# A change to a kernel

A Trainium2 kernel in raw Bass for eight cores. Each change is traced through the code before it is run; then its result is given, and at the end why.

## The inputs

From the reference program:

~~~python
kernel_name = 'mk_macaron_d2_jaxref_r8_055f7f'
~~~

The reference program's inputs, by name, type and shape, before any split over the cores:

~~~text
L0_attn_x: float32 [4, 512, 128]
L0_attn_w_qkv: float32 [128, 384]
L0_attn_w_proj: float32 [128, 128]
L0_attn_b_proj: float32 [128]
L0_ffn_g1: float32 [128]
L0_ffn_Wq: float32 [128, 128]
L0_ffn_Wdkv: float32 [128, 64]
L0_ffn_Wuk: float32 [64, 128]
L0_ffn_Wuv: float32 [64, 128]
L0_ffn_Wo: float32 [128, 128]
L0_ffn_g2: float32 [128]
L0_ffn_gate_w: float32 [128, 8]
L0_ffn_w1: float32 [8, 128, 256]
L0_ffn_w2: float32 [8, 256, 128]
L1_attn_ln1_g: float32 [4, 128]
L1_attn_ln1_b: float32 [4, 128]
L1_attn_Wq: float32 [4, 128, 256]
L1_attn_bq: float32 [4, 256]
L1_attn_Wk: float32 [4, 128, 256]
L1_attn_bk: float32 [4, 256]
L1_attn_w_g: float32 [4, 256, 1]
L1_attn_Wp: float32 [4, 256, 256]
L1_attn_bp: float32 [4, 256]
L1_attn_Wf: float32 [4, 256, 128]
L1_attn_bf: float32 [4, 128]
L1_attn_ln2_g: float32 [4, 128]
L1_attn_ln2_b: float32 [4, 128]
L1_attn_W1: float32 [4, 128, 512]
L1_attn_b1: float32 [4, 512]
L1_attn_W2: float32 [4, 512, 128]
L1_attn_b2: float32 [4, 128]
L1_ffn_Wr: float32 [8, 128]
L1_ffn_Wqkv: float32 [8, 128, 384]
L1_ffn_Wo: float32 [8, 128, 128]
~~~

## The kernel

This version passes the check below. Parts that the changes do not touch are left out, as marked.

~~~python
from contextlib import ExitStack
import numpy as np
import concourse.bass as bass
from concourse import mybir
P = 128
BATCHES = 4
CORES = 8
B = 1
N = 512
D = 128
NT = N // P
TILES = B * NT
H = 16
HD = D // H
QUADS = H // 4
SLOT = 64
KEY_BUFS = 5
QUERY_BUFS = 3
EXPERTS = 8
EXP_DIM = 256
DEPTH = 4
ADIM = 256
HID = 512
MEXP = 8
MK = 64
ROT = 64
NEG = -1.0e30
ALU = mybir.AluOpType
ACT = mybir.ActivationFunctionType
F32 = mybir.dt.float32
BF16 = mybir.dt.bfloat16
AX = mybir.AxisListType
class Signal:
    def __init__(self, sem, per):
        self.sem, self.per = sem, per
    def __call__(self, b, k):
        return b * self.per + k
class Chain:
    def __init__(self, eng, sem):
        self.eng, self.sem, self.n = eng, sem, 0
    def __call__(self, ins):
        ins.then_inc(self.sem, 1)
        self.n += 1
    def wait(self):
        self.eng.wait_ge(self.sem, self.n)
    def wait_apart(self, go):
        self.wait()
        self.eng.sem_inc(go, 1)
class Semaphores:
    def __init__(self, nc, ctx):
        self.nc, self.taken = nc, []
        ctx.callback(self.give_back)
    def __call__(self, name):
        self.taken.append(self.nc.alloc_semaphore(name))
        return self.taken[-1]
    def give_back(self):
        self.nc.clear_and_free_semaphores(self.taken)
        self.nc.all_engine_barrier()
class Kernel:
    pass
def keep_clock(pe, k, bank, n):
    for _ in range(n):
        pe.matmul(bank[:, :], k.identb[:, :], k.blank[:, :], start=True, stop=True)
def load_table(act, k, function):
    act.activation(k.unread[:, :], k.ident[:, 0:1], function)
def open_buffers(nc, ctx, k):
    def sb(name, shape, dt=F32):
        return ctx.enter_context(nc.sbuf_tensor(name, shape, dt))
    k.x = sb("x", [P, TILES, D])
# ... lines 70 to 77 stand in the diff
    k.w_mla = sb("w_mla", [P, 3 * D])
    k.w_mla_out = sb("w_mla_out", [P, D])
    k.w_att = sb("w_att", [P, 3 * D])
    k.w_att_out = sb("w_att_out", [P, D])
    k.b_att = sb("b_att", [P, D])
    k.w1 = sb("expert_w1", [P, EXPERTS, EXP_DIM])
    k.w2 = sb("expert_w2", [P, EXPERTS, EXP_DIM // P, D])
    k.gate_w = sb("gate_w", [P, EXPERTS])
    k.g2 = sb("g2", [P, 1])
    k.router_rows = sb("router_rows", [MEXP, P])
    k.w_qkv = sb("mosa_w_qkv", [P, MEXP, 3 * D])
    k.w_rot = sb("mosa_w_rot", [P, MEXP, 2, ROT])
    k.w_out = sb("mosa_w_out", [P, MEXP, D])
    k.rope = sb("rope", [P, NT, P])
    k.blank = sb("blank", [P, N], BF16)
    k.x_in, k.mla_in, k.mla_out_in, k.att_in = (ctx.enter_context(nc.semaphore(n)) for n in (
        "x_in", "mla_weights_in", "mla_out_weights_in", "att_weights_in"))
    k.experts_in = ctx.enter_context(nc.semaphore("experts_weights_in"))
    k.mosa_in = ctx.enter_context(nc.semaphore("mosa_weights_in"))
    k.rot_made = ctx.enter_context(nc.semaphore("rot_weights_made"))
    k.bank = [ctx.enter_context(nc.psum_tensor(f"bank{i}", [P, 512], F32)) for i in range(8)]
class Raw:
    pass
def open_raw(nc, ctx, k):
    def sb(name, shape):
        return ctx.enter_context(nc.sbuf_tensor(f"raw_{name}", shape, F32))
    w = k.raw = Raw()
    w.wdkv = sb("wdkv", [P, 64])
    w.wukv = sb("wukv", [64, 2 * D])
    w.wdkvT = sb("wdkvT", [64, P])
    w.wq = sb("wq", [P, D])
    w.g1 = sb("g1", [P, 1])
def open_attention(nc, ctx, k):
    def sb(name, shape, dt=F32):
        return ctx.enter_context(nc.sbuf_tensor(f"attn_{name}", shape, dt))
    k.q_parts = sb("q_parts", [P, NT, H, SLOT], BF16)
    k.k_parts = sb("k_parts", [P, NT, H, SLOT], BF16)
    k.v_ones = sb("v_ones", [P, NT, H, 32])
    k.kT = sb("kT", [P, KEY_BUFS, 2, N], BF16)
def setup(nc, k, a):
    w = k.raw
    with ExitStack() as ctx:
        take = Semaphores(nc, ctx)
        consts, ident_ok, blank_ok = take("consts_made"), take("ident_made"), take("blank_made")
        with nc.Block() as block:
            @block.sync
            def _(sp):
                sp.dma_start(w.wdkv[:, :], a["L0_ffn_Wdkv"]).then_inc(k.mla_in, 16)
                sp.dma_start(w.g1[:, :], a["L0_ffn_g1"].rearrange("(p o) -> p o", o=1)).then_inc(k.mla_in, 16)
                sp.dma_start(w.wq[:, :], a["L0_ffn_Wq"]).then_inc(k.mla_in, 16)
                sp.dma_start(w.wukv[:, 0:D], a["L0_ffn_Wuk"]).then_inc(k.mla_in, 16)
                sp.dma_start(w.wukv[:, D:2 * D], a["L0_ffn_Wuv"]).then_inc(k.mla_in, 16)
            @block.scalar
            def _(act):
                act.dma_start(k.x[:, :, :], a["L0_attn_x"].rearrange("b (t p) d -> p (b t) d", p=P)).then_inc(k.x_in, 16)
            @block.gpsimd
            def _(pool):
                pool.memset(k.ident[:, :], 0.0).then_inc(consts, 1)
# ... lines 136 to 145 stand in the diff
                pool.wait_ge(ident_ok, 3)
                pool.tensor_copy(k.identb[:, :], k.ident[:, :]).then_inc(blank_ok, 1)
                pool.memset(k.blank[:, :], 0.0).then_inc(blank_ok, 1)
                pool.memset(k.q_parts[:, :, :, 51:SLOT], 0.0)
            @block.vector
            def _(dve):
                dve.memset(k.kT[:, :, :, :], 0.0)
# ... lines 153 to 159 stand in the diff
                keep_clock(pe, k, k.bank[7], 3)
class MlaFold:
    def __init__(self, nc, ctx, k):
        self.k = k
        self.scaled, self.ps, self.evac, self.done, self.ones = (ctx.enter_context(nc.semaphore(n)) for n in (
            "mla_scaled", "mla_fold_ps", "mla_fold_evac", "mla_folded", "ones_made"))
    def load(self, sp, a):
        k = self.k
        sp.dma_start(k.w_mla_out[:, :], a["L0_ffn_Wo"]).then_inc(k.mla_out_in, 16)
        sp.dma_start(k.gate_w[:, :], a["L0_ffn_gate_w"]).then_inc(k.experts_in, 16)
        sp.dma_start(k.g2[:, :], a["L0_ffn_g2"].rearrange("(p o) -> p o", o=1)).then_inc(k.experts_in, 16)
        sp.dma_start(k.w1[:, :, :], a["L0_ffn_w1"].rearrange("e d h -> d e h")).then_inc(k.experts_in, 16)
        sp.dma_start(k.w2[:, :, :, :], a["L0_ffn_w2"].rearrange("e (c p) d -> p e c d", p=P)).then_inc(k.experts_in, 16)
        sp.dma_start(k.w_qkv_in[:, :], a["L0_attn_w_qkv"]).then_inc(k.att_in, 16)
        sp.dma_start(k.w_att_out[:, :], a["L0_attn_w_proj"]).then_inc(k.att_in, 16)
        sp.dma_start(k.b_att[:, :], a["L0_attn_b_proj"].partition_broadcast(P)).then_inc(k.att_in, 16)
        sp.dma_start(k.router_rows[:, :], a["L1_ffn_Wr"]).then_inc(k.mosa_in, 16)
        sp.dma_start(k.w_qkv[:, :, :], a["L1_ffn_Wqkv"].rearrange("e d j -> d e j")).then_inc(k.mosa_in, 16)
        sp.dma_start(k.w_out[:, :, :], a["L1_ffn_Wo"].rearrange("e d j -> d e j")).then_inc(k.mosa_in, 16)
        sp.dma_start(k.rope[:, :, :], a["rope"].rearrange("(t p) j -> p t j", p=P)).then_inc(k.mosa_in, 16)
    def pool(self, pool):
        v_ones = self.k.v_ones
        pool.memset(v_ones[:, :, :, :], 0.0).then_inc(self.ones, 1)
        pool.wait_ge(self.ones, 1)
        pool.memset(v_ones[:, :, :, HD:HD + 1], 1.0).then_inc(self.ones, 1)
    def dve_scale(self, dve):
        w = self.k.raw
        dve.wait_ge(self.k.mla_in, 16 * 5)
        dve.tensor_scalar(w.wdkv[:, :], w.wdkv[:, :], w.g1[:, 0:1], None, ALU.mult).then_inc(self.scaled, 1)
        dve.tensor_scalar(w.wq[:, :], w.wq[:, :], w.g1[:, 0:1], HD ** -0.5, ALU.mult, ALU.mult).then_inc(self.scaled, 1)
        dve.wait_ge(self.ps, 1)
        dve.tensor_copy(w.wdkvT[:, :], self.k.bank[6][0:64, 0:P]).then_inc(self.evac, 1)
    def dve_evacuate(self, dve):
        k = self.k
        dve.wait_ge(self.ps, 2)
        dve.tensor_copy(k.w_mla[:, 0:D], k.bank[4][:, 0:D]).then_inc(self.done, 1)
        dve.wait_ge(self.ps, 3)
        dve.tensor_copy(k.w_mla[:, D:3 * D], k.bank[3][:, 0:2 * D]).then_inc(self.done, 1)
    def pe(self, pe):
        k, w = self.k, self.k.raw
        keep_clock(pe, k, k.bank[5], 1)
        pe.wait_ge(self.scaled, 1)
        pe.matmul(k.bank[6][0:64, 0:P], w.wdkv[:, :], k.centre[:, :], start=True, stop=True).then_inc(self.ps, 1)
        pe.wait_ge(self.scaled, 2)
        pe.matmul(k.bank[4][:, 0:D], k.centre[:, :], w.wq[:, :], start=True, stop=True).then_inc(self.ps, 1)
        keep_clock(pe, k, k.bank[5], 1)
        pe.wait_ge(self.evac, 1)
        pe.matmul(k.bank[3][:, 0:2 * D], w.wdkvT[:, :], w.wukv[:, :], start=True, stop=True).then_inc(self.ps, 1)
        keep_clock(pe, k, k.bank[5], 1)
        pe.wait_ge(self.done, 2)
def attention(nc, k, name, causal, fold=None, a=None):
    with ExitStack() as ctx:
        take = Semaphores(nc, ctx)
        def sb(n, shape, dt=F32):
            return ctx.enter_context(nc.sbuf_tensor(f"{name}_{n}", shape, dt))
        def sem(n):
            return take(f"{name}_{n}")
        def signal(n, per):
            return Signal(sem(n), per)
        w_in, w_out = (k.w_mla, k.w_mla_out) if causal else (k.w_att, k.w_att_out)
        eps = 1e-5
        stats = sb("stats", [P, TILES, 6])
        mv = sb("mv", [P, TILES, 2])
        half2 = sb("half2", [P, 2, TILES])
        var = sb("var", [P, 2, TILES])
        scale = sb("scale", [P, 2, TILES])
        xT = sb("xT", [P, N])
        rest = sb("rest", [P, NT, 2, D])
        hi = sb("hi", [P, NT, 2, D], BF16)
# ... lines 229 to 235 stand in the diff
        probs = sb("probs", [P, 2, 4, NT * N])
        oT = sb("oT", [P, 2, N])
        rsum = sb("rsum", [P, 2, NT, 4])
        o = sb("o", [P, NT, D])
        oTn = sb("oTn", [P, N])
        bank = k.bank
        TQ = bank[0][:, 0:256].bitcast(BF16)
        TK = bank[0][:, 256:512].bitcast(BF16)
        S1 = [bank[1], bank[2], bank[7]]
        AV = bank[3]
        S2 = [bank[4], bank[5], bank[6]]
        X = bank[0]
        XT = [bank[7], bank[0]]
        QK, V = bank[1:5], bank[5]
        XQ = TQ
        END_O, END_T, END_P = (bank[4], bank[5]), (bank[6], bank[0]), (bank[1], bank[2])
        if causal:
            at = {0: 0, 1: 512, 3: 896, 2: 1024}
            rounds = [[(j, 0, 0)] for j in range(2)] + [[(j, 1, 0), (j, 3, 384)] for j in range(2)]
            rounds += [[(j, 2, 0)] for j in range(2)]
            key_order = (0, 1, 3, 2)
        else:
            at = {kt: 512 * kt for kt in range(NT)}
            rounds = [[(j, kt, 0)] for kt in range(NT) for j in range(2)]
            key_order = tuple(range(NT))
        R = len(rounds)
        PAIRS = H // 2
        def q_from(kt):
            return P * kt if causal else 0
        def keys(t):
            return P * (t + 1) if causal else N
        s_go, s_half, s_var, s_scale = sem("pool_go"), sem("half_set"), sem("var_done"), sem("scale_done")
        s_aggr, base_made = sem("aggr_done"), sem("base_made")
        xT_ps = signal("xT_ps", 2)
        xT_sb = signal("xT_sb", 2)
        qk_ps, v_ps = signal("qk_ps", NT), signal("v_ps", NT)
        hi_sb = signal("hi_sb", NT)
        v_sb = signal("v_sb", NT)
        rest_sb = signal("rest_sb", NT)
        s_stats = sem("stats_done")
        split = [sem("split_first"), sem("split_rest")]
        HEAD_GROUPS = (slice(0, 4), slice(4, H))
        parts_placed = [sem("parts_placed_first"), sem("parts_placed_rest")]
        turned_max = signal("turned_max", PAIRS)
        k_sb = signal("k_sb", PAIRS)
        max_ps = signal("max_ps", PAIRS * 2 * NT)
        max_read = signal("max_read", PAIRS * 2 * NT)
        max_part = signal("max_part", 3 * PAIRS)
        max_rows = signal("max_rows", PAIRS)
        turned_q = signal("turned_q", PAIRS)
        q_sb = signal("q_sb", PAIRS)
        score_ps = signal("score_ps", PAIRS * R)
        probs_sb = signal("probs_sb", PAIRS * R)
        av_ps = signal("av_ps", QUADS)
        av_sb = signal("av_sb", QUADS)
        turned_o = signal("turned_o", QUADS)
        sum_inv = signal("sum_inv", QUADS)
        o_sb = signal("o_sb", QUADS)
        oT_ps = signal("oT_ps", 1)
        oT_sb = signal("oT_sb", 1)
        proj_ps = signal("proj_ps", 1)
        timed, START = [], 13.8
        for p in range(PAIRS):
            first = 8 * p
            timed.append((max(first - 10.3, -2 + 4.5 * p), ("turn_max", p)))
            timed += [(max(first - 9.3, -1 + 4.5 * p) + 0.8 * i, ("turn_max_out", p, i)) for i in range(3)]
            timed += [(first + 2 * t + j, ("max", p, t, j)) for t in range(NT) for j in range(2)]
            timed += [(first + 7.1, ("max_rows", p)), (first + 10.9, ("turn_q", p)), (first + 11.9, ("turn_q_out", p))]
            timed += [(first + START + r * 8 / R, ("score", p, r)) for r in range(R)]
        for g in range(QUADS):
            last = 8 * (2 * g + 1) + START
            ends = [last + (r + 1) * 8 / R for kt in key_order
                    for r in range(R) if (1, kt) in [c[:2] for c in rounds[r]]]
            final = g == QUADS - 1
            timed += [(e + (1.5 if final else 2.3), ("av", g, kt)) for e, kt in zip(ends, key_order)]
            if not final:
                timed += [(ends[-1] + 3.7, ("av_out", g)), (ends[-1] + 6.3, ("o", g)), (ends[-1] + 7.5, ("o_out", g))]
        steps = [s for _, s in sorted(timed, key=lambda e: e[0])]
        steps = [("x_turned",), ("qkv",)] + steps + [("end",)]
        in_x = ("x_turned", "turn_max", "turn_q")
        def run(eng, does):
            last = None
            for s in steps:
                if s[0] in does:
                    does[s[0]](0, *s[1:], **({"x_was": last} if s[0] in in_x and does is PE_DOES else {}))
                if s[0] in in_x:
                    last = s
        PE_DOES = {}
        def wait_x_free(eng, x_was):
            if x_was is None:
                return
            kind, at = x_was[0], x_was[1:]
            if kind == "x_turned":
                eng.wait_ge(xT_sb.sem, 2)
            elif kind == "turn_max":
                eng.wait_ge(k_sb.sem, k_sb(0, at[0] + 1))
            elif kind == "turn_q":
                eng.wait_ge(q_sb.sem, at[0] + 1)
        with nc.Block() as block:
            @block.sync
            def _(sp):
                if fold:
                    fold.load(sp, a)
                else:
                    sp.nop()
            @block.gpsimd
            def _(pool):
                pool.memset(half2[:, :, :], -0.5).then_inc(s_half, 1)
                pool.wait_ge(s_half, 1)
                for i in range(2):
                    pool.wait_ge(s_var, i + 1)
                    own = slice(2 * i, 2 * i + 2)
                    pool.tensor_tensor(scale[:, 1, own], var[:, 1, own], half2[:, 1, own], ALU.pow).then_inc(s_scale, 1)
                def wait_apart(s, value):
                    pool.wait_ge(s.sem, value)
                    pool.sem_inc(s_go, 1)
                def max_rows_step(b, p):
                    hs = slice(2 * p, 2 * p + 2)
# ... lines 354 to 362 stand in the diff
                    pool.tensor_copy(nm_mid[:, hs, :], nm_rest[:, hs, :]).then_inc(max_part.sem, 1)
                    pool.wait_ge(max_part.sem, max_part(b, 3 * p + 3))
                    pool.tensor_tensor(rows(2), nm_rest[:, hs, :], nm_mid[:, hs, :], ALU.subtract)
                    pool.tensor_copy(rows(1), nm_mid[:, hs, :]).then_inc(max_rows.sem, 1)
                if fold:
                    fold.pool(pool)
                run(pool, {"max_rows": max_rows_step})
                if causal:
                    pool.tensor_tensor(scale[:, 0, :], var[:, 0, :], half2[:, 0, :], ALU.pow).then_inc(s_scale, 1)
                    pool.wait_ge(s_scale, 3)
                    for t in range(NT):
                        pool.tensor_scalar(k.y[:, t, :], k.x[:, t, :], mv[:, t, 0:1], scale[:, 0, t:t + 1],
                                           ALU.subtract, ALU.mult).then_inc(base_made, 1)
                else:
                    pool.wait_ge(xT_sb.sem, 2)
                    pool.wait_ge(k.att_in, 16 * 3)
                    for t in range(NT):
                        pool.tensor_tensor(k.x[:, t, :], k.x[:, t, :], k.b_att[:, :], ALU.add).then_inc(base_made, 1)
            @block.scalar
            def _(act):
                def x_turned_step(b):
                    for i in range(2):
                        act.wait_ge(xT_ps.sem, xT_ps(b, i + 1))
                        act.copy(xT[:, N // 2 * i:N // 2 * (i + 1)], XT[i][:, 0:N // 2]).then_inc(xT_sb.sem, 1)
                def qkv_step(b):
                    for t in range(NT):
                        if t % 2 == 0:
                            act.wait_ge(s_scale, t // 2 + 1)
                        act.wait_ge(qk_ps.sem, qk_ps(b, t + 1))
                        act.mul(hi[:, t, :, :].rearrange("p s d -> p (s d)"), QK[t][:, 0:2 * D],
                                scale[:, 1, t:t + 1]).then_inc(hi_sb.sem, 1)
                    if fold:
                        act.wait_ge(fold.ones, 2)
                    act.wait_ge(v_ps.sem, 1)
                    for t in range(NT):
                        act.mul(v_ones[:, t, :, 0:HD], V[:, P * t:P * t + P].rearrange("p (h e) -> p h e", e=HD),
                                scale[:, 1, t:t + 1]).then_inc(v_sb.sem, 1)
                    load_table(act, k, ACT.Exp)
                def turn_max_out(b, p, i):
                    if i == 0:
                        act.wait_ge(turned_max.sem, turned_max(b, p + 1))
                        if p >= QUERY_BUFS:
                            act.wait_ge(max_ps.sem, max_ps(b, 8 * (p - QUERY_BUFS + 1)))
                        act.copy(qT_max[:, p % QUERY_BUFS, :], TQ[:, :])
                        return
                    if i == 1 and p >= KEY_BUFS:
                        act.wait_ge(score_ps.sem, score_ps(b, R * (p - KEY_BUFS + 1)))
                    own = slice(SLOT * (i - 1), SLOT * i)
                    ins = act.copy(kT[own, p % KEY_BUFS, i - 1, :], TK[own, :])
                    if i == 2:
                        ins.then_inc(k_sb.sem, 1)
                def score_step(b, p, r):
                    n, g = R * p + r, p // 2
                    act.wait_ge(score_ps.sem, score_ps(b, n + 1))
                    if r == 0 and p % 2 == 0 and g >= 2:
                        act.wait_ge(av_ps.sem, av_ps(b, g - 1))
                    j, kt = rounds[r][0][:2]
                    w = sum(N - q_from(c[1]) for c in rounds[r])
                    act.activation(probs[:, g % 2, 2 * (p % 2) + j, at[kt]:at[kt] + w], S2[n % 3][:, 0:w],
                                   ACT.Exp).then_inc(probs_sb.sem, 1)
                def av_out(b, g):
                    act.wait_ge(av_ps.sem, av_ps(b, g + 1))
                    act.copy(oT[:, g % 2, :], AV[:, :]).then_inc(av_sb.sem, 1)
                def end(b):
                    for i in range(2):
                        half = slice(N // 2 * i, N // 2 * (i + 1))
                        act.wait_ge(av_ps.sem, av_ps(b, QUADS))
                        act.copy(oT[:, 1, half], AV[:, half]).then_inc(av_sb.sem, 1)
                    for i in range(2):
                        act.wait_ge(oT_ps.sem, i + 1)
                        act.copy(oTn[:, N // 2 * i:N // 2 * (i + 1)], END_T[i][:, 0:N // 2]).then_inc(oT_sb.sem, 1)
                run(act, {"x_turned": x_turned_step, "qkv": qkv_step, "turn_max_out": turn_max_out, "score": score_step,
                          "av_out": av_out, "end": end})
            @block.vector
            def _(dve):
                def variances(i, tiles):
                    for t in tiles:
                        ins = dve.bn_stats(stats[:, t, :], k.x[:, t, :])
                    ins.then_inc(s_stats, 1)
                    dve.wait_ge(s_stats, i + 1)
                    for t in tiles:
                        ins = dve.bn_aggr(mv[:, t, :], stats[:, t, :])
                    ins.then_inc(s_aggr, 1)
                    dve.wait_ge(s_aggr, i + 1)
                    own = slice(tiles[0], tiles[-1] + 1)
                    dve.tensor_scalar(var[:, 0, own], mv[:, own, 1], eps, None, ALU.add)
                    dve.tensor_scalar(var[:, 1, own], mv[:, own, 1], 1.0 + 1e-6 if causal else 1.0,
                                      1e-6 * eps if causal else eps, ALU.mult, ALU.add).then_inc(s_var, 1)
                dve.wait_ge(k.x_in, 16)
                for i in range(2):
                    variances(i, range(2 * i, 2 * i + 2))
                    if fold and i == 0:
                        fold.dve_scale(dve)
                if fold:
                    fold.dve_evacuate(dve)
                dve.memset(q_parts[:, :, :, 48:51], 0.0)
                def rests(t):
                    dve.wait_ge(hi_sb.sem, hi_sb(0, t + 1))
                    dve.scalar_tensor_tensor(rest[:, t, :, :].rearrange("p s d -> p (s d)"), QK[t][:, 0:2 * D],
                                             scale[:, 1, t:t + 1], hi[:, t, :, :].rearrange("p s d -> p (s d)"),
                                             ALU.mult, ALU.subtract).then_inc(rest_sb.sem, 1)
                def place(hs, split, placed):
                    def heads(part, i):
                        return part[:, :, i, :].rearrange("p t (h e) -> p t h e", e=HD)[:, :, hs, :]
                    def slot(dst, s):
                        return dst[:, :, hs, 8 * s:8 * s + 8]
                    def thrice(part, i):
                        return heads(part, i).unsqueeze(3).to_broadcast([P, NT, hs.stop - hs.start, 3, HD])
                    def slots(dst, s):
                        return dst[:, :, hs, HD * s:HD * (s + 3)].rearrange("p t h (r e) -> p t h r e", e=HD)
                    dve.tensor_copy(slot(q_parts, 1), heads(rest, 0))
                    dve.tensor_copy(slot(k_parts, 3), heads(rest, 1)).then_inc(split, 1)
                    dve.tensor_copy(slots(k_parts, 0), thrice(hi, 1))
                    dve.tensor_copy(slots(q_parts, 2), thrice(hi, 0))
                    dve.wait_ge(split, 1)
                    dve.tensor_tensor(slot(q_parts, 0), heads(rest, 0), slot(q_parts, 1), ALU.subtract)
                    dve.tensor_tensor(slot(k_parts, 4), heads(rest, 1), slot(k_parts, 3), ALU.subtract)
                    dve.tensor_copy(slot(k_parts, 5), slot(k_parts, 3))
                    dve.tensor_copy(slot(q_parts, 5), slot(q_parts, 1)).then_inc(placed, 1)
                for t in range(NT):
                    rests(t)
                dve.wait_ge(rest_sb.sem, rest_sb(0, NT))
                for hs, own, placed in zip(HEAD_GROUPS, split, parts_placed):
                    place(hs, own, placed)
# ... lines 487 to 494 stand in the diff
                        dve.wait_ge(score_ps.sem, score_ps(b, R * (p - 3)))
                    dve.tensor_copy(qT[:, (p // 2) % 2, p % 2, :], XQ[:, :]).then_inc(q_sb.sem, 1)
                def normed(g, i, src, tiles):
                    Xo = src.rearrange("p (t j e) -> p t j e", t=tiles.stop - tiles.start, j=4)
                    sums = rsum[:, g % 2, tiles, :]
                    dve.reciprocal(sums, Xo[:, :, :, HD]).then_inc(sum_inv.sem, 1)
                    dve.wait_ge(sum_inv.sem, sum_inv(0, g + i + 1))
                    oo = o[:, tiles, :].rearrange("p t (g j e) -> p t g j e", g=QUADS, j=4)
                    dve.tensor_tensor(oo[:, :, g, :, :], Xo[:, :, :, 0:HD],
                                      sums.unsqueeze(3).to_broadcast([P, tiles.stop - tiles.start, 4, HD]),
                                      ALU.mult).then_inc(o_sb.sem, 1)
                def o_step(b, g):
                    dve.wait_ge(turned_o.sem, turned_o(b, g + 1))
                    normed(g, 0, AV[:, :], slice(0, NT))
                def end(b):
                    for i in range(2):
                        dve.wait_ge(turned_o.sem, turned_o(b, QUADS + i))
                        normed(QUADS - 1, i, END_O[i][:, 0:N // 2], slice(2 * i, 2 * i + 2))
                    dve.wait_ge(base_made, NT)
                    for i in range(2):
                        dve.wait_ge(proj_ps.sem, i + 1)
                        tok = (k.y if causal else k.x)[:, 2 * i:2 * i + 2, :]
                        dve.tensor_tensor(tok, END_P[i][:, 0:N // 2].rearrange("p (t d) -> p t d", t=2), tok, ALU.add)
                run(dve, {"max": max_step, "turn_q_out": turn_q_step,
                          "o_out": o_step, "end": end})
            @block.tensor
            def _(pe):
                def x_turned_step(b, x_was):
                    pe.wait_ge(k.x_in, 16)
                    for t in range(NT):
                        ins = pe.transpose(XT[t // 2][:, P * (t % 2):P * (t % 2) + P], k.x[:, t, :], k.ident[:, :])
                        if t % 2:
                            ins.then_inc(xT_ps.sem, 1)
                def qkv_step(b):
                    if fold:
                        fold.pe(pe)
                    for t in range(NT):
                        if t % 2 == 0:
                            pe.wait_ge(xT_sb.sem, xT_sb(b, t // 2 + 1))
                        pe.matmul(QK[t][:, 0:2 * D], xT[:, P * t:P * t + P],
                                  w_in[:, 0:2 * D], start=True, stop=True).then_inc(qk_ps.sem, 1)
                    for t in range(NT):
                        ins = pe.matmul(V[:, P * t:P * t + P], xT[:, P * t:P * t + P], w_in[:, 2 * D:3 * D],
                                        start=True, stop=True)
                    ins.then_inc(v_ps.sem, 1)
                    keep_clock(pe, k, bank[6], 9)
                def turn(dst, parts, p):
                    for t in range(NT):
                        ins = pe.transpose(dst[:, P * t:P * t + P],
                                           parts[:, t, 2 * p:2 * p + 2, :].rearrange("p h s -> p (h s)"),
                                           k.identb[:, :])
                    return ins
                def turn_max_step(b, p, x_was):
                    if p in (0, 2):
                        pe.wait_ge(parts_placed[p // 2], 1)
                    wait_x_free(pe, x_was)
                    turn(TQ, q_parts, p)
                    turn(TK, k_parts, p).then_inc(turned_max.sem, 1)
                    if p == 0:
                        keep_clock(pe, k, bank[6], 8)
                def max_step(b, p, t, j):
                    if p == 0 and t == 0 and j == 0:
                        pe.wait_ge(rest_sb.sem, rest_sb(b, NT))
                        pe.wait_ge(v_sb.sem, v_sb(b, NT))
                    if t == 0 and j == 0:
                        pe.wait_ge(k_sb.sem, k_sb(b, p + 1))
                    n = 8 * p + 2 * t + j
# ... lines 562 to 571 stand in the diff
                    wait_x_free(pe, x_was)
                    turn(XQ, q_parts, p).then_inc(turned_q.sem, 1)
                def score_step(b, p, r):
                    n, buf = R * p + r, (p // 2) % 2
                    if r == 0:
                        pe.wait_ge(q_sb.sem, q_sb(b, p + 1))
                    if n >= 3:
                        pe.wait_ge(probs_sb.sem, probs_sb(b, n - 2))
                    for j, kt, col in rounds[r]:
                        w = N - q_from(kt)
                        out = S2[n % 3]
                        ins = pe.matmul(out[:, col:col + w], kT[:, p % KEY_BUFS, j, P * kt:P * kt + P],
                                        qT[:, buf, p % 2, q_from(kt):N], start=True, stop=not causal)
                        if causal:
                            ins = pe.matmul(out[:, col:col + P], k.identb[:, :], k.mask_kq[:, :],
                                            start=False, stop=True)
                    ins.then_inc(score_ps.sem, 1)
                def av_step(b, g, kt):
                    done = max(r for r in range(R) if kt in [c[1] for c in rounds[r]])
                    pe.wait_ge(probs_sb.sem, probs_sb(b, R * (2 * g + 1) + done + 1))
                    if kt == key_order[0] and g:
                        pe.wait_ge(o_sb.sem, o_sb(b, g))
                    for j in range(4):
                        w = N - q_from(kt)
                        ins = pe.matmul(AV[32 * j:32 * j + 32, q_from(kt):N], v_ones[:, kt, 4 * g + j, :],
                                        probs[:, g % 2, j, at[kt]:at[kt] + w], start=kt == key_order[0],
                                        stop=kt == key_order[-1])
                    if kt == key_order[-1]:
                        ins.then_inc(av_ps.sem, 1)
                def o_step(b, g):
                    pe.wait_ge(av_sb.sem, av_sb(b, g + 1))
                    for t in range(NT):
                        ins = pe.transpose(AV[:, P * t:P * t + P], oT[:, g % 2, P * t:P * t + P], k.ident[:, :])
                    ins.then_inc(turned_o.sem, 1)
                def end(b):
                    pe.wait_ge(k.mla_out_in if causal else k.att_in, 16 * (1 if causal else 3))
                    for i in range(2):
                        pe.wait_ge(av_sb.sem, av_sb(b, QUADS + i))
                        for t in range(2):
                            u = 2 * i + t
                            ins = pe.transpose(END_O[i][:, P * t:P * t + P], oT[:, 1, P * u:P * u + P], k.ident[:, :])
                        ins.then_inc(turned_o.sem, 1)
                    for i in range(2):
                        pe.wait_ge(o_sb.sem, o_sb(b, QUADS + i))
                        for t in range(2):
                            ins = pe.transpose(END_T[i][:, P * t:P * t + P], o[:, 2 * i + t, :], k.ident[:, :])
                        ins.then_inc(oT_ps.sem, 1)
                    for i in range(2):
                        pe.wait_ge(oT_sb.sem, i + 1)
                        for t in range(2):
                            u = 2 * i + t
                            ins = pe.matmul(END_P[i][:, P * t:P * t + P], oTn[:, P * u:P * u + P], w_out[:, :],
                                            start=True, stop=True)
                        ins.then_inc(proj_ps.sem, 1)
                    keep_clock(pe, k, bank[7], 4)
                PE_DOES.update({"x_turned": x_turned_step, "qkv": qkv_step, "turn_max": turn_max_step, "max": max_step,
                                "turn_q": turn_q_step, "score": score_step, "av": av_step, "o": o_step,
                                "end": end})
                run(pe, PE_DOES)
def experts(nc, k, a, name):
    with ExitStack() as ctx:
        take = Semaphores(nc, ctx)
        def sb(n, shape, dt=F32):
            return ctx.enter_context(nc.sbuf_tensor(f"{name}_{n}", shape, dt))
        def sem(n):
            return take(f"{name}_{n}")
        CH = EXP_DIM // P
        FAR = -3.0e38
        TAKEN = 3.0e38
        LAST = EXPERTS - 1
        HALVES, HT, HN = 2, NT // 2, N // 2
        w1, w2, gate_w, g2 = k.w1, k.w2, k.gate_w, k.g2
        squares = sb("squares", [P, NT, D])
        ms = sb("ms", [P, NT])
        half2 = sb("half2", [P, NT])
        var = sb("var", [P, NT])
        rms = sb("rms", [P, NT])
        h = sb("h", [P, NT, D])
        hT = sb("hT", [P, N])
        logits = sb("logits", [P, NT, 16])
# ... lines 652 to 673 left out
        with nc.Block() as block:
# ... lines 675 to 709 left out
            def _(dve):
# ... lines 711 to 749 left out
                own(dve.tensor_reduce(total[:, :], shares[:, :, :], AX.X, ALU.add))
# ... lines 751 to 834 left out
def mosa(nc, k, name, make_rot, out=None, stored=None):
    with ExitStack() as ctx:
        take = Semaphores(nc, ctx)
        def sb(n, shape, dt=F32):
            return ctx.enter_context(nc.sbuf_tensor(f"{name}_{n}", shape, dt))
# ... lines 840 to 842 left out
        PAIRS = E // 2
# ... lines 844 to 917 left out
        with nc.Block() as block:
# ... lines 919 to 929 left out
            def _(pool):
# ... lines 931 to 944 left out
                pool.affine_select(out=upto[:, :, :], in_=upto[:, :, :], compare_op=ALU.is_ge, fill=0.0, base=0,
                                   pattern=[[-P, NT], [1, N]], channel_multiplier=-1).then_inc(s_made2, 1)
                for e2 in range(2):
                    own = select[:, :, MK * e2:MK * e2 + MK]
                    pool.affine_select(out=own, in_=own, compare_op=ALU.not_equal, fill=1.0, base=-e2,
                                       pattern=[[-2, PAIRS], [0, MK]], channel_multiplier=1).then_inc(s_made2, 1)
                pool.affine_select(out=order_mask[:, :], in_=order_mask[:, :], compare_op=ALU.is_ge, fill=NEG, base=0,
# ... lines 952 to 1019 left out
            def _(dve):
# ... lines 1021 to 1098 left out
                own(dve.tensor_reduce(top[:, :], scores[:, :, :], AX.X, ALU.max))
# ... lines 1100 to 1104 left out
                own(dve.tensor_reduce(total[:, :], diag[:, :, :], AX.X, ALU.add))
# ... lines 1106 to 1119 left out
            def _(pe):
# ... lines 1121 to 1151 left out
                for c in range(NT):
                    ins = pe.transpose(CHOSEN[:, R // 2 * c:R // 2 * (c + 1)].bitcast(BF16), chosen[:, P * c:P * c + P],
                                       k.identb[0:R, 0:R])
# ... lines 1155 to 1162 left out
                for c in range(NT):
                    ins = pe.transpose(RANKT[:, R // 2 * c:R // 2 * (c + 1)].bitcast(BF16), rank[:, P * c:P * c + P],
                                       k.identb[0:R, 0:R])
# ... lines 1166 to 1275 left out
    def sb(name, shape, dt=F32):
        return ctx.enter_context(nc.sbuf_tensor(f"add_{name}", shape, dt))
# ... lines 1278 to 1369 left out
        ins = pe.matmul(Bk[:, KV:JOINED], w.k_side[:, l, c, 1:1 + D], w.k_side[:, l, c, :],
                        start=c == 0, stop=c == C2 - 1)
# ... lines 1372 to 1384 left out
        ins = pe.matmul(F[:, KEEP:KEEP + D], w.vecs[:, col:col + 1].to_broadcast([P, P]), w.q_side[:, l, c, QF:QG],
                        start=c == 0, stop=c == C2 - 1)
# ... lines 1387 to 1441 left out
def additive(nc, k, name="add"):
    with ExitStack() as ctx:
        take = Semaphores(nc, ctx)
        def sb(n, shape, dt=F32):
            return ctx.enter_context(nc.sbuf_tensor(f"{name}_{n}", shape, dt))
# ... lines 1447 to 1484 left out
        kT = sb("kT", [P, C2, N])
# ... lines 1486 to 1516 left out
        with nc.Block() as block:
# ... lines 1518 to 1570 left out
            def _(act):
                load_table(act, k, ACT.Gelu)
                for i in range(DEPTH):
# ... lines 1574 to 1589 left out
                    for c in range(C2):
                        act.wait_ge(keys_ps.sem, keys_ps(i, c + 1))
                        act.activation(kT[:, c, :], KEYS[c][:, :], ACT.Identity,
# ... lines 1593 to 1609 left out
            def _(dve):
# ... lines 1611 to 1647 left out
                for i in range(DEPTH):
# ... lines 1649 to 1676 left out
                    dve.tensor_reduce(part_sums[:, :], token_sums[:, :, :].rearrange("p t s -> p s t"), AX.X,
# ... lines 1678 to 1738 left out
            def _(pe):
# ... lines 1740 to 1745 left out
                for i in range(DEPTH):
# ... lines 1747 to 1793 left out
                    for t in range(NT):
                        for c in range(C2):
                            ins = pe.matmul(KP[t][:, 0:D], kT[:, c, P * t:P * t + P], wG[:, c, :],
# ... lines 1797 to 1859 left out
        shape = [B] + list(arr.shape[1:]) if name == "L0_attn_x" else arr.shape
# ... lines 1861 to 1868 left out
~~~

## The check

Each version is built for the chip and then run in the instruction-level simulator with its race detector on. The run must end, and the outputs must be finite and agree with the reference within bounds. A version can fail by a data race, a semaphore race, a deadlock, NaN or inf, wrong values, a read of memory that it has not written, or a refusal by the build. The simulator fills memory that was never written with NaN and refuses most reads of bytes that still belong to an earlier tile. The race detector takes semaphore waits and drains, with what follows from them, as order. Queue order serves between TensorE's matmuls and transposes, except in the row-tile case below; on another engine it does not order a compute instruction's write after an earlier compute instruction's read, whatever the distance. It also counts as data races, when nothing orders them, two engines on one PSUM bank and 32-partition quadrant, reads included; two matmuls from different row tiles of one tiling mode into one bank and quadrant; and two Pool instructions in which different Q7 cores both read or both write the same 16 partitions, the cores being counted from each operand's start partition. A wait on an engine's compute instruction covers its earlier compute instructions. Most reads of SBUF or PSUM bytes last written under another tensor's name are refused, padding included.

## Change 1, to the kernel above

~~~diff
--- before.py
+++ after.py
@@ -70,8 +70,9 @@
     k.y = sb("y", [P, TILES, D])
     k.ident = sb("ident", [P, P])
     k.identb = sb("identb", [P, P], BF16)
-    k.mask_qk = sb("mask_qk", [P, P], BF16)
     k.mask_kq = sb("mask_kq", [P, P], BF16)
+    k.mask_wide = sb("mask_wide", [P, N])
+    k.masked = sb("masked", [P, 4, N], BF16)
     k.unread = sb("unread", [P, 1])
     k.centre = sb("centre", [P, P])
     k.w_qkv_in = sb("w_qkv_in", [P, 3 * D])
@@ -136,10 +137,10 @@
                 pool.wait_ge(consts, 1)
                 pool.affine_select(out=k.ident[:, :], in_=k.ident[:, :], compare_op=ALU.not_equal, fill=1.0,
                                    base=0, pattern=[[-1, P]], channel_multiplier=1).then_inc(ident_ok, 1)
-                pool.memset(k.mask_qk[:, :], 0.0).then_inc(consts, 1)
+                pool.memset(k.mask_wide[:, :], 0.0).then_inc(consts, 1)
                 pool.memset(k.mask_kq[:, :], 0.0).then_inc(consts, 1)
                 pool.wait_ge(consts, 3)
-                pool.affine_select(out=k.mask_qk[:, :], in_=k.mask_qk[:, :], compare_op=ALU.is_ge, fill=NEG,
+                pool.affine_select(out=k.mask_wide[:, N - P:N], in_=k.mask_wide[:, N - P:N], compare_op=ALU.is_ge, fill=NEG,
                                    base=0, pattern=[[-1, P]], channel_multiplier=1).then_inc(ident_ok, 1)
                 pool.affine_select(out=k.mask_kq[:, :], in_=k.mask_kq[:, :], compare_op=ALU.is_ge, fill=NEG,
                                    base=0, pattern=[[1, P]], channel_multiplier=-1).then_inc(ident_ok, 1)
@@ -153,7 +154,7 @@
                 dve.wait_ge(ident_ok, 1)
                 dve.tensor_scalar(k.centre[:, :], k.ident[:, :], 1.0 / D, None, ALU.subtract)
                 dve.memset(k.k_parts[:, :, :, 51:SLOT], 0.0)
-                dve.memset(k.k_parts[:, :, :, 48:51], 1.0)
+                dve.memset(k.k_parts[:, :, :, 48:51], -1.0)
             @block.tensor
             def _(pe):
                 pe.wait_ge(blank_ok, 2)
@@ -229,7 +230,7 @@
         q_parts, k_parts, v_ones, kT = k.q_parts, k.k_parts, k.v_ones, k.kT
         qT_max = sb("qT_max", [P, QUERY_BUFS, N], BF16)
         qT = sb("qT", [P, 2, 2, N], BF16)
-        negmax = sb("negmax", [P, H, NT])
+        rowmax = sb("rowmax", [P, H, NT])
         nm_rest = sb("nm_rest", [P, H, NT])
         nm_hi = sb("nm_hi", [P, H, NT], BF16)
         nm_mid = sb("nm_mid", [P, H, NT], BF16)
@@ -354,9 +355,9 @@
                     def rows(i):
                         return q_parts[:, :, hs, 48 + i].rearrange("p t h -> p h t")
                     wait_apart(max_read, max_read(b, 8 * (p + 1)))
-                    pool.tensor_copy(nm_hi[:, hs, :], negmax[:, hs, :]).then_inc(max_part.sem, 1)
+                    pool.tensor_copy(nm_hi[:, hs, :], rowmax[:, hs, :]).then_inc(max_part.sem, 1)
                     pool.wait_ge(max_part.sem, max_part(b, 3 * p + 1))
-                    pool.tensor_tensor(nm_rest[:, hs, :], negmax[:, hs, :], nm_hi[:, hs, :],
+                    pool.tensor_tensor(nm_rest[:, hs, :], rowmax[:, hs, :], nm_hi[:, hs, :],
                                        ALU.subtract).then_inc(max_part.sem, 1)
                     pool.tensor_copy(rows(0), nm_hi[:, hs, :])
                     wait_apart(max_part, max_part(b, 3 * p + 2))
@@ -487,8 +488,14 @@
                 def max_step(b, p, t, j):
                     n = 8 * p + 2 * t + j
                     dve.wait_ge(max_ps.sem, max_ps(b, n + 1))
-                    dve.tensor_reduce(negmax[:, 2 * p + j, t:t + 1], S1[n % 3][:, 0:keys(t)], AX.X, ALU.max,
-                                      negate=True).then_inc(max_read.sem, 1)
+                    row = rowmax[:, 2 * p + j, t:t + 1]
+                    if causal:
+                        if n >= 4:
+                            dve.wait_ge(max_read.sem, max_read(b, n - 3))
+                        dve.tensor_tensor_reduce(k.masked[:, n % 4, 0:keys(t)], S1[n % 3][:, 0:keys(t)], k.mask_wide[:, N - keys(t):N],
+                                                 1.0, NEG, ALU.add, ALU.max, row).then_inc(max_read.sem, 1)
+                    else:
+                        dve.tensor_reduce(row, S1[n % 3][:, 0:keys(t)], AX.X, ALU.max).then_inc(max_read.sem, 1)
                 def turn_q_step(b, p):
                     dve.wait_ge(turned_q.sem, turned_q(b, p + 1))
                     if p >= 4:
@@ -562,10 +569,7 @@
                     if n >= 3:
                         pe.wait_ge(max_read.sem, max_read(b, n - 2))
                     ins = pe.matmul(S1[n % 3][:, 0:keys(t)], qT_max[:, p % QUERY_BUFS, P * t:P * t + P],
-                                    kT[:, p % KEY_BUFS, j, 0:keys(t)], start=True, stop=not causal)
-                    if causal:
-                        ins = pe.matmul(S1[n % 3][:, P * t:P * t + P], k.identb[:, :], k.mask_qk[:, :],
-                                        start=False, stop=True)
+                                    kT[:, p % KEY_BUFS, j, 0:keys(t)], start=True, stop=True)
                     ins.then_inc(max_ps.sem, 1)
                 def turn_q_step(b, p, x_was):
                     pe.wait_ge(max_rows.sem, max_rows(b, p + 1))
~~~

### Trace

**Step 1. The hunks, in order.**
- `open_buffers`: `k.mask_qk` (bf16 [P,P]) goes. `k.mask_wide` (fp32 [P,512]) and `k.masked` (bf16 [P,4,512]) come.
- Setup, Pool: the memset of `mask_qk` becomes one of `mask_wide`. The `affine_select` now works on columns N-P:N of `mask_wide`. The increments of `consts` and `ident_ok` stay in place.
- Setup, DVE: `k_parts[..., 48:51]` becomes -1.0 in place of 1.0.
- Attention: `negmax` is renamed `rowmax` with the same shape.
- Pool `max_rows_step`: reads `rowmax` in two places.
- DVE `max_step`: the causal path uses `tensor_tensor_reduce` from S1 and `mask_wide` into `masked[:, n % 4]` and a row, with a wait on `max_read`. The other path is a plain max reduce without negate.
- PE `max_step`: the mask matmul goes, and the score matmul takes `stop=True`.

**Step 2. Space.** The growth per partition is 2048 + 4096 - 256 = 5888 bytes. The attention phase can be roughly summed. `probs` is 65536, the MOSA and expert weights about 39000, and `kT`, `q_parts`, `k_parts` and `v_ones` 34816. The other printed buffers add some 40 KB. That is near 180 KB against about 208 KiB usable. The allocations of the mosa and additive phases are partly unprinted, so their totals cannot be formed. No overflow is shown.

**Step 3. Setup counts.** Is `consts` still 3 at `pool.wait_ge(consts, 3)`? The increments are the ident memset (1), the `mask_wide` memset (2) and the `mask_kq` memset (3). The in-place select on `mask_wide` therefore follows a completed memset. `ident_ok` gains one each from ident, `mask_wide` and `mask_kq`, which matches `pool.wait_ge(ident_ok, 3)`. The DVE wait `ident_ok >= 1` still follows the ident select, which is issued before the wait for 3 and is the first increment. The other two selects are issued later on Pool. Could one of them meet the wait first? They sit behind the same queue positions as before, and each Pool queue is strict FIFO, so the count sequence is unchanged.

**Step 4. Who orders `mask_wide` before DVE's read?** The reader has moved from PE to DVE. The final writer increments `ident_ok`, and Pool waits for 3 before the `identb` copy. After the block, `give_back` runs `clear_and_free_semaphores` and `self.nc.all_engine_barrier()`. DVE in attention comes after that barrier, and Pool had observed the select's completion before reaching it. The bytes 0:N-P are zeros from the memset and N-P:N come from the select, all under the name `mask_wide`. No unwritten byte is read.

**Step 5. Mask geometry.** The select keeps where p - c >= 0, with c the column inside the last 128, and fills NEG where c > p. Partitions of S1 are queries, since `qT_max[:, ..., P*t:P*t+P]` is stationary, and columns are keys.
- t=0: keys = 128, window 384:512, all of it the triangle. Correct.
- t=2: keys = 384, window 128:512. The first 256 columns are zero and the last 128 are the triangle on keys 256..383. Correct.
- t=3: window 0:512, triangle on 384..511. Correct.

Both inputs and the output have shape [128, keys(t)].

**Step 6. Legality of the new DVE instruction.** `in0` is fp32 PSUM and `in1` is fp32 SBUF. The Trainium skill's PSUM page allows at most one tensor input from PSUM, and there is exactly one. The hang rule for differing quadrants needs two SBUF tensor inputs, and all operands start at partition 0 in any case. The output is bf16 in SBUF, not PSUM, so the rule on narrow writes does not apply. -1e30 fits in bf16's range. The arguments read as scale 1.0, initial NEG, add then max, result in `row` [P,1] fp32. Max is not an additive accumulation into a low-precision output, and `row` is fp32. Each causal row has at least its diagonal key, so the result is a real score. Had the maximum been rounded to bf16, the softmax would shift by a common amount that the `v_ones` sum column cancels. The value is insensitive to that.

**Step 7. `masked` slots.** A write after a write in slot n % 4 needs instruction n-4 complete.
- n=0..3 take slots 0..3 with no wait. First use, nothing to order.
- n=4: `max_read >= max_read(0,1)` = 1, so instruction 0 is done, slot 0.
- n=31: waits 28, so instructions 0..27 are done and slot 3's last user was 27. Exact.
- n=63: waits 60, so instruction 59 is done, slot 3.

Nothing else reads `masked`, and the second attention is not causal and never touches it. The wait is on earlier instructions of the same queue, so it always gets met.

**Step 8. `max_read` as a signal.** One increment per (p,t,j) still comes from DVE on both branches. If the accumulator read is a second instruction, as the skill's Vector page describes, does the increment cover `row`? It is attached to the whole builder call, whose output `row` is; nothing printed separates them. PE waits `max_read(b, n - 2)` before reusing S1[n % 3]: n=3 waits 1, so bank 1's reader 0 is done. Pool waits 8(p+1), so all rows of the pair are present. The bank guard therefore holds.

**Step 9. PE without the mask matmul.** The remaining matmul carries `start=True` and `then_inc(max_ps.sem, 1)`, one per n as before. It writes columns 0:keys(t), exactly those that DVE reads. The scores above the diagonal come from real keys and are finite. `mask_kq` is still used in the score step. No printed line reads `mask_qk`; omitted lines cannot be inspected.

**Step 10. The sign.** Before, rows 48..50 of q held pieces of -max, times 1.0. Now `rowmax` is positive max, split as hi, mid and rest by subtraction, and the k entries are -1.0, exact in bf16. The product is -(hi+mid+lo) = -max. Does turning the sign disturb the max pass itself? `turn_max` p copies q_parts before `max_rows` p fills 48:51, where DVE's `memset(q_parts[:, :, :, 48:51], 0.0)` stands. 0 times -1 adds nothing. PE's turn for pair p is ordered before Pool's write, through `max_ps` and then `max_read`.

**Step 11. The second attention.** `k_parts` 48:51 persists at -1, since `place` writes slots 0 to 5, columns 0..47 only. Its `else` branch drops `negate=True`, and Pool's split code is shared. The signs agree in the causal and in the non-causal attention. The memset of q_parts 48:51 runs again before reuse.

**Step 12. Weighing.** No fault is found in the counts, the mask window, the sign or the operand rules. The riskiest new access is the reuse of `masked[:, n % 4]`, closed by `dve.wait_ge(max_read.sem, max_read(b, n - 3))`. What remains uncertain is the builder's handling of `tensor_tensor_reduce` and space in unprinted phases. The forecast is that the version passes.

Verdict before the run: it passes the check (chance of passing: 84 in 100).

### Result

The version passed the check. It also gave the right result on a Trainium2 chip.

## Why change 1 passed

A near version failed with a data race:

~~~text
RaceCondition: Single-core race (core 0)
WRITE(masked) without proper synchronization with prior op WRITE(masked) which is DVE instruction #43, but this WRITE is only synchronized with DVE instructions through #36.
Prior Instruction I-482 : DVE TENSOR_TENSOR_REDUCE_ADD_MAX wait:S[mla1_max_ps]>=1 out=[dt.float32@masked_set:[[512, 128], [1, 128]], dt.float32@mla1_rowmax_set:[[64, 128], [1, 1]]] in=[dt.float32@bank1_set:[[512, 128], [1, 128]], dt.float32@mask_wide_set+384:[[512, 128], [1, 128]], -1000000000000000000000000000000, 1] isa_opcode=174 verify=True op_name=TENSOR_TENSOR_REDUCE_ADD_MAX rd1_en=True subdim=0 shape=CustomDveShape.TTSS imm2=0.0 row=1 perf_max=0 stateful=False 
[cut]
~~~

From that version to this one:

~~~diff
--- before.py
+++ after.py
@@ -73,5 +73,5 @@
     k.mask_kq = sb("mask_kq", [P, P], BF16)
     k.mask_wide = sb("mask_wide", [P, N])
-    k.masked = sb("masked", [P, N])
+    k.masked = sb("masked", [P, 4, N], BF16)
     k.unread = sb("unread", [P, 1])
     k.centre = sb("centre", [P, P])
@@ -491,5 +491,7 @@
                     row = rowmax[:, 2 * p + j, t:t + 1]
                     if causal:
-                        dve.tensor_tensor_reduce(k.masked[:, 0:keys(t)], S1[n % 3][:, 0:keys(t)], k.mask_wide[:, N - keys(t):N],
+                        if n >= 4:
+                            dve.wait_ge(max_read.sem, max_read(b, n - 3))
+                        dve.tensor_tensor_reduce(k.masked[:, n % 4, 0:keys(t)], S1[n % 3][:, 0:keys(t)], k.mask_wide[:, N - keys(t):N],
                                                  1.0, NEG, ALU.add, ALU.max, row).then_inc(max_read.sem, 1)
                     else:
~~~

The riskiest place is the scratch output of `tensor_tensor_reduce`. The near version kept one `masked` [P, N] for all calls. The message names two DVE writes to `masked`. The prior op waits `mla1_max_ps` >= 1, so it is n = 0, and the later one is likely n = 1. That one waits only for `max_ps` 2, and PE reads `max_read` only for n >= 3, so nothing orders it after n = 0. Queue position on DVE did not count: the write was "only synchronized with DVE instructions through #36" while the prior was #43. That rule comes from the message and the check. The Trainium skill agrees in spirit, calling the DVE pipeline flush no data-visibility fence, though its measurements are of reads after writes.

This version writes `k.masked[:, n % 4, ...]`. Calls 0 to 3 use distinct slots. From n = 4, `dve.wait_ge(max_read.sem, max_read(b, n - 3))` covers call n - 4, the slot's last writer. The chain through PE also covers it: the matmul of n waits `max_read(b, n - 2)`, so call n - 3 is complete before `max_ps` reaches n + 1. The four slots are thus the essential part, and the explicit wait repeats an order already there. Four slots without the wait: not run.

Mask window, single PSUM input and the -1.0 sign hold as well.

The trace in hindsight. The forecast was right. Step 7 decided it, finding the slot reuse safe: n = 4 waits 1, n = 31 waits 28, n = 63 waits 60, all recounted and correct. Step 12 credits the explicit wait with closing the reuse, which it does, but the trace did not notice that PE's `max_read(b, n - 2)` wait already implies it. Step 2 left the space of later phases open and step 9 left unseen uses of `mask_qk` open; both rested on left-out lines, and the result settles that the build accepts them. The result also settles step 8's doubt, that the increment covers `row`.

To carry over. When a reduce on VectorE gains a full-size scratch output, check the scratch as a written buffer: two writes on the same queue need a wait, direct or through another engine, or an explicit drain, or separate slots, even if nobody reads it.
